# A change to a kernel

A Trainium2 kernel in raw Bass. Each change is traced through the code before it is run; then its result is given, and at the end why.

## The inputs

From the reference program:

~~~python
kernel_name = 'mk_seq_preln_d1_jaxref_r2_7b48f2'
_drawn_inputs = setup_inputs
def setup_inputs(seed: int=0):
    np.random.seed(seed)
    _w = jnp.asarray
    def _L0_attn_setup():
        import jax, jax.numpy as jnp
        import numpy as np
        D_MODEL = 512
        D_STATE = 128
        key = jax.random.key(seed)
        ks = jax.random.split(key, 16)
        dm, ds = (D_MODEL, D_STATE)
        def lin(kw, kb, out_f, in_f):
            bound = 1.0 / np.sqrt(in_f)
            W = jax.random.uniform(kw, (out_f, in_f), jnp.float32, -bound, bound)
            b = jax.random.uniform(kb, (out_f,), jnp.float32, -bound, bound)
            return (W, b)
        x = jax.random.normal(ks[0], (8, 1024, dm), jnp.float32)
        A = jax.random.normal(ks[1], (ds, ds), jnp.float32) * 0.05
        B_w, B_b = lin(ks[2], ks[3], ds, dm)
        C_w, C_b = lin(ks[4], ks[5], dm, ds)
        D_w, D_b = lin(ks[6], ks[7], dm, dm)
        s_w1, s_b1 = lin(ks[8], ks[9], dm // 2, dm)
        s_w2, s_b2 = lin(ks[10], ks[11], ds, dm // 2)
        g_w, g_b = lin(ks[12], ks[13], dm, dm)
        return {'x': x, 'A': A, 'B_w': B_w, 'B_b': B_b, 'C_w': C_w, 'C_b': C_b, 'D_w': D_w, 'D_b': D_b, 's_w1': s_w1, 's_b1': s_b1, 's_w2': s_w2, 's_b2': s_b2, 'g_w': g_w, 'g_b': g_b}
    _L0_attn_in = _L0_attn_setup()
    def _L0_ffn_setup():
        import jax, jax.numpy as jnp
        import numpy as np
        B, S, H, E = (2, 4096, 512, 8)
        SCALE = 0.5
        key = jax.random.key(seed)
        k1, k2 = jax.random.split(key)
        x = jax.random.normal(k1, (B, S, H), dtype=jnp.float32)
        gate_w = jax.random.normal(k2, (E, H), dtype=jnp.float32) * 0.02
        coeff = SCALE * (1.0 + 0.05 * jnp.arange(E, dtype=jnp.float32))
        expert_w = coeff[:, None, None] * jnp.eye(H, dtype=jnp.float32)
        return {'x': x, 'gate_w': gate_w, 'expert_w': expert_w}
    _L0_ffn_in = _L0_ffn_setup()
    _d = {'L0_attn_x': _L0_attn_in['x'], 'L0_attn_A': _L0_attn_in['A'], 'L0_attn_B_w': _L0_attn_in['B_w'], 'L0_attn_B_b': _L0_attn_in['B_b'], 'L0_attn_C_w': _L0_attn_in['C_w'], 'L0_attn_C_b': _L0_attn_in['C_b'], 'L0_attn_D_w': _L0_attn_in['D_w'], 'L0_attn_D_b': _L0_attn_in['D_b'], 'L0_attn_s_w1': _L0_attn_in['s_w1'], 'L0_attn_s_b1': _L0_attn_in['s_b1'], 'L0_attn_s_w2': _L0_attn_in['s_w2'], 'L0_attn_s_b2': _L0_attn_in['s_b2'], 'L0_attn_g_w': _L0_attn_in['g_w'], 'L0_attn_g_b': _L0_attn_in['g_b'], 'L0_ffn_gate_w': _L0_ffn_in['gate_w'], 'L0_ffn_expert_w': _L0_ffn_in['expert_w']}
    _x0 = _d['L0_attn_x']
    _d['L0_attn_x'] = jax.random.normal(jax.random.fold_in(jax.random.key(seed), 1), (2, 4096, 512), dtype=_x0.dtype)
    del _x0
    return _d
def setup_inputs(seed=0):
    import zlib
    import numpy as np
    out = dict(_drawn_inputs(seed))
    spreads = {}
    factors = {'L0_attn_B_b': 8.0,
     'L0_attn_D_b': 4.368,
     'L0_attn_s_w1': 6.165,
     'L0_attn_s_b1': 46.174,
     'L0_attn_s_w2': 6.0,
     'L0_attn_s_b2': 64.0,
     'L0_attn_g_b': 8.0}
    for name, (base, spread) in spreads.items():
        noise = np.random.default_rng([zlib.crc32(name.encode()), seed]).standard_normal(out[name].shape)
        drawn = base * np.exp(spread * noise) if base else spread * noise
        out[name] = jnp.asarray(drawn.astype(out[name].dtype))
    for name, factor in factors.items():
        out[name] = (out[name] * factor).astype(out[name].dtype)
    return out
~~~

## The kernel

This version passes the check below. Parts that the changes do not touch are left out, as marked.

~~~python
import concourse.bass as bass
from concourse import mybir
from contextlib import ExitStack
def preln_ssm_moe_kernel(nc, x, A, B_w, B_b, C_w, C_b, D_w, D_b, s_w1, s_b1, s_w2, s_b2, g_w, g_b,
                         gate_w, expert_w, out):
    f32, f32r, bf16, i32 = mybir.dt.float32, mybir.dt.float32r, mybir.dt.bfloat16, mybir.dt.int32
    ALU, ACT, AX = mybir.AluOpType, mybir.ActivationFunctionType, mybir.AxisListType
    P = 128
    NB, S, D = x.shape
    NS = A.shape[0]
    DH = s_w1.shape[0]
    E = expert_w.shape[0]
    KD, KH = D // P, DH // P
    EPS = 1e-5
    TB = 512
    SB = TB // NB
    NT = TB // P
    NBLK = NB * S // TB
    LASTB = NBLK - 1
    J = 2
    PAIRS = SB // J
    CW = PAIRS * NB
    CH = PAIRS // 2
    CHUNK = 2 * J
    LEVELS = [2 ** i for i in range((CH - 1).bit_length())]
    NSTEP = 3 + len(LEVELS) + 1
    POWERS = [1, J] + [CHUNK * o for o in LEVELS]
    RW = D + 4
    SHIFT, RSTD, TID, GAIN = D, D + 1, D + 2, D + 3
    REG = NB * S + P
    DUMMY = E * REG
    SLOTS = NB * S // P + E - 1
    OOB = NB * S
    RING = 3
    M = 4
    FULL = SLOTS // M
    EARLY = ((NBLK - 2) * TB // P - (E - 1)) // M
    FIRST = EARLY * M
    TABLE = max(FIRST, SLOTS - FIRST)
    SC_RANK, SC_COUNT, SC_TURN = 2 * NT * E, 3 * NT * E, 2 * P
    x_t = [x[n].rearrange("(b t p) d -> b p t d", t=SB // P, p=P) for n in range(NB)]
    out_rows = out.rearrange("n s d -> (n s) d")
    routed = nc.dram_tensor("routed_rows", (DUMMY + P, RW), f32, kind="Internal").ap()
    def wait(eng, sem, value):
        if not isinstance(value, int) or value > 0:
            eng.wait_ge(sem, value)
    with ExitStack() as keep:
        def psum(name):
            return keep.enter_context(nc.psum_tensor(name, [P, 512], f32))
        def sem(name):
            return keep.enter_context(nc.semaphore(name))
        def kb(name, shape, dt=f32):
            return keep.enter_context(nc.sbuf_tensor(name, shape, dt))
        Y = [psum(f"y{i}") for i in range(NT)]
        G, TP, SA, SC = psum("gates"), psum("turned"), psum("scan"), psum("scores")
        XT_BANKS = [SA, TP, SC, G]
        raw = kb("raw_weights", [P, RING, KD, D])
        ident = kb("ident", [P, P])
        tri, ones = kb("strictly_before", [P, P], bf16), kb("ones", [P, P], bf16)
# ... lines 60 to 64 left out
        xrow = [kb(f"x1_rows{q}", [P, NT, RW]) for q in range(2)]
        yb = kb("y_biased", [P, NT, D])
        x2T = kb("x1T_hi", [P, KD, 2 * P], f32r), kb("x1T_lo", [P, KD, 2 * P], f32r)
        scT = kb("scoresT", [2 * E, 2 * P])
        gateT = kb("gateT", [P, KD, 2, E], f32r)
# ... lines 70 to 88 left out
        upto, before, shift = kb("taken_upto", [1, E]), kb("taken_before", [1, E]), kb("taken_shift", [1, E])
# ... lines 90 to 97 left out
        with ExitStack() as main:
            def sb(name, shape, dt=f32):
                return main.enter_context(nc.sbuf_tensor(name, shape, dt))
            def pair(name, shape):
                return sb(name + "_hi", shape, f32r), sb(name + "_lo", shape, f32r)
# ... lines 103 to 105 left out
            AT = pair("A_powers", [P, len(POWERS), NS])
# ... lines 107 to 111 left out
            silu = sb("silu", [P, KH, TB])
            sT = pair("siluT", [P, KH, TB])
            sel = sb("select", [P, TB])
            z = sb("z", [P, J, PAIRS, NB])
            zp = pair("z_half", [P, CW])
            hT = pair("hT", [P, TB])
        with ExitStack() as later:
            We = [later.enter_context(nc.sbuf_tensor("expert" + h, [P, E, KD, D], f32r)) for h in ("_hi", "_lo")]
        first_of, last_of = (z[:, j].rearrange("p c n -> p (c n)") for j in range(J))
        middle, end = (z[:, J - 1].rearrange("p (c a) n -> p a c n", a=2)[:, a] for a in range(2))
        powT, powP = yb[:].rearrange("p t d -> p (t d)"), gate[:].rearrange("p t d -> p (t d)")
        raw_C, raw_A, raw_gate = powT[:, 10 * NS:14 * NS], powT[:, 14 * NS:15 * NS], powP[0:E, 8 * NS:8 * NS + D]
        S_ = {}
        for name in ("bias_loaded cols_loaded A_loaded s1_loaded aux_loaded xin_loaded consts_made consts2_made pad_made ident_made "
                     "bias_sum w_turned w_hi w_lo pow_psum pow_copied pow_hi pow_lo "
                     "gate_stats gate_mean gate_centred stats1 mv1_ready ve1_ready rstd1_ready neg1_ready shift1_ready xn_ready xT_psum xT_hi xT_lo "
                     "s1_psum s1_sig silu_ready silu_hi silu_lo bt_psum s2_psum sel_ready "
                     "scan_psum scan_part scan_sum scan_hi scan_lo down_psum h_sum h_hi h_lo u_ready carry_ready "
                     "g_psum g_sum gate_ready y_psum yb_ready gated x1_ready "
                     "stats2 mv2_ready ve2_ready rstd2_ready negm2_ready shift_ready gain_ready x2T_psum x2T_hi x2T_lo "
                     "scoresT_psum scoresT_ready scores_psum scores_ready top_ready sig_warm hit_ready cand_ready best_ready onehot_ready "
# ... lines 133 to 141 left out
        def counted_waits(eng, *waits):
            waits = [(sem, v if isinstance(v, int) else eng.to_reg(v)) for sem, v in waits]
            eng.wait_ge(S_["ident_made"], 1)
            for sem, v in waits:
                wait(eng, sem, v)
        def by_block(bank):
            return bank[:].rearrange("p (k t) -> p k t", k=KD)
        def token_order(t):
            return t[:].rearrange("p (n c j) -> p j c n", n=NB, j=J)
        JOBS = []
        for k in range(KD):
            JOBS.append(([(raw[:, 0, f, k * P:(k + 1) * P], f * P, P) for f in range(KH)], DH,
# ... lines 154 to 165 left out
        RAW_NEED = [32, 16, 16]
        PREP_BANKS, POW_BANK = Y[:NT - 1], Y[NT - 1]
        JOB_LOAD = ([(S_["s1_loaded"], 16)] * KD + [(raw_loaded[0], RAW_NEED[0])] * 2
# ... lines 169 to 173 left out
        PK = [1] + [2 ** i for i in range(1, POWERS[-1].bit_length() - 1)]
# ... lines 175 to 180 left out
        ROUNDS = [[("T", 1, 0, 0)], [("T", 2, 1, 1), ("P", 2, 1, 1)],
# ... lines 182 to 184 left out
        COPIED = [sum(len(done) for done in ROUNDS[:n]) for n in range(len(ROUNDS) + 1)]
        STAGES = [[("pow", 0), ("pow", 1), ("pow", 2), ("job", 0), ("pow", 3), ("job", 1), ("job", 2), ("pow", 4)]
# ... lines 187 to 190 left out
        EBANKS = [G] + Y
        NE = E * KD
        NEB = len(EBANKS)
        E_STEPS = [9, 12, 16, 18, 21, 28]
        POOL_PIECES = [0, 1, 2, 3, 4, 8, 9, 12, 15, 16, 17, 18, 22, 26]
        def by_pool(n):
            return n in POOL_PIECES
        def pool_count(n):
            return sum(map(by_pool, range(n)))
        def dve_count(n):
            return n - pool_count(n)
        def turn_bank(b, i):
            return SA if b == LASTB and i % 2 else TP
        block = keep.enter_context(nc.Block())
        def load_expert(eng, e):
            eng.dma_start(raw[:, e % RING], expert_w[e].rearrange("(f p) d -> p f d", p=P)
                          ).then_inc(raw_loaded[e % RING], 16)
        @block.sync
        def _(sp):
            def load_x(b):
                wait(sp, S_["xn_ready"], NT * b)
                for n in range(NB):
                    sp.dma_start(xin[:, 2 * n:2 * n + 2, :], x_t[n][b]).then_inc(S_["xin_loaded"], 16)
# ... lines 214 to 335 left out
            def body(b, q):
                if b > 0:
                    residual(b - 1, 1 - q)
                if b < LASTB:
                    rstd1(b + 1)
                if b >= 2:
                    scatter(b - 2, q)
                if b > 0:
                    rstd2(b - 1, 1 - q)
# ... lines 345 to 347 left out
            def experts(first, end):
                for n in filter(by_pool, range(first, end)):
                    pool.wait_ge(S_["expert_hi"], n + 1)
                    pool.wait_ge(S_["expert_full"], pool_count(n) + 1)
                    hi, lo = We[0][:, n // KD, n % KD, :], We[1][:, n // KD, n % KD, :]
                    nc.gpsimd.tensor_tensor(lo, lo.bitcast(f32), hi.bitcast(f32), ALU.subtract
                                            ).then_inc(S_["expert_lo_pool"], 1)
# ... lines 355 to 384 left out
        def _(act):
# ... lines 386 to 388 left out
            def prep(stage):
                for what, n in STAGES[stage]:
# ... lines 391 to 396 left out
                    else:
                        act.wait_ge(S_["w_turned"], n + 1)
                        nc.scalar.activation(JOBS[n][2][0], job_view(n), ACT.Copy).then_inc(S_["w_hi"], 1)
            def powers_hi():
                act.wait_ge(S_["pow_copied"], COPIED[-1])
                nc.scalar.activation(AT[0][:].rearrange("p k s -> p (k s)"), powT[:, 0:len(POWERS) * NS],
                                     ACT.Copy).then_inc(S_["pow_hi"], 1)
            prep(0)
            act.wait_ge(S_["cols_loaded"], 16 * (KH + 2))
            def tail_hi(b, i):
                act.wait_ge(S_["x2T_psum"], NT * b + i + 1)
                nc.scalar.activation(x2T[0][:, :, i % 2 * P:(i % 2 + 1) * P], by_block(turn_bank(b, i)), ACT.Copy
                                     ).then_inc(S_["x2T_hi"], 1)
            def scoresT(b, pair):
                act.wait_ge(S_["scoresT_psum"], 2 * b + pair + 1)
                nc.scalar.activation(scT[:], SC[0:2 * E, SC_TURN:], ACT.Copy).then_inc(S_["scoresT_ready"], 1)
            def gates(b, i):
                act.wait_ge(S_["g_sum"], NT * b + i + 1)
                nc.scalar.activation(gate[:, i, :], gate[:, i, :], ACT.Sigmoid).then_inc(S_["gate_ready"], 1)
            def normalise1(b, i):
                act.wait_ge(S_["shift1_ready"], b + 1)
                act.wait_ge(S_["xT_psum"], NT * b)
                nc.scalar.activation(xn[:, i, :], xin[:, i, :], ACT.Identity, bias=shift1[:, i:i + 1],
                                     scale=rs1[:, i:i + 1]).then_inc(S_["xn_ready"], 1)
            def body(b):
                tail = b > 0
                ahead = b < LASTB
                for i in range(NT):
                    act.wait_ge(S_["xT_psum"], NT * b + i + 1)
                    nc.scalar.activation(xT[0][:, :, i * P:(i + 1) * P], by_block(XT_BANKS[i]), ACT.Copy
                                         ).then_inc(S_["xT_hi"], 1)
                if not tail:
                    prep(1)
                for m in range(KH):
                    act.wait_ge(S_["s1_psum"], KH * b + m + 1)
                    wait(act, S_["silu_lo"], KH * (b - 1) + m + 1)
                    nc.scalar.activation(silu[:, m, :], (TP, G)[m][:], ACT.Sigmoid, bias=b1[:, m:m + 1]
                                         ).then_inc(S_["s1_sig"], 1)
                    if not tail:
                        prep(2 + m)
                    act.wait_ge(S_["silu_ready"], KH * b + m + 1)
                    nc.scalar.activation(sT[0][:, m, :], silu[:, m, :], ACT.Copy).then_inc(S_["silu_hi"], 1)
                if not tail:
                    prep(2 + KH)
                    powers_hi()
                act.wait_ge(S_["s2_psum"], b + 1)
                nc.scalar.activation(sel[:], SC[:], ACT.Sigmoid, bias=b2[:]).then_inc(S_["sel_ready"], 1)
                if tail:
                    tail_hi(b - 1, 0)
                    tail_hi(b - 1, 1)
                    scoresT(b - 1, 0)
                    tail_hi(b - 1, 2)
                if ahead:
                    normalise1(b + 1, 0)
                gates(b, 0)
                if tail:
                    tail_hi(b - 1, 3)
                if ahead:
                    normalise1(b + 1, 1)
                if tail:
                    scoresT(b - 1, 1)
                if ahead:
                    normalise1(b + 1, 2)
                gates(b, 1)
                if ahead:
                    normalise1(b + 1, 3)
                gates(b, 2)
                act.wait_ge(S_["h_sum"], b + 1)
                nc.scalar.activation(token_order(hT[0]), z[:], ACT.Copy).then_inc(S_["h_hi"], 1)
                gates(b, 3)
            for b in range(NBLK):
                body(b)
            def experts(first, end):
                for n in range(first, end):
                    act.wait_ge(S_["expert_turned"], n + 1)
                    nc.scalar.activation(We[0][:, n // KD, n % KD, :], EBANKS[n % NEB][:], ACT.Copy
                                         ).then_inc(S_["expert_hi"], 1)
                    if by_pool(n):
                        nc.scalar.activation(We[1][:, n // KD, n % KD, :].bitcast(f32), EBANKS[n % NEB][:], ACT.Copy
                                             ).then_inc(S_["expert_full"], 1)
                    if n % KD == KD - 1 and n // KD + RING < E:
                        load_expert(act, n // KD + RING)
# ... lines 479 to 514 left out
        def _(dve):
            def ln1_stats(b, i):
                if i == 0:
                    dve.wait_ge(S_["xin_loaded"], 16 * NB * (b + 1))
                nc.vector.bn_stats(st1[:, i, :], xin[:, i, :]).then_inc(S_["stats1"], 1)
            def ln1_mv(b):
                counted_waits(dve, (S_["stats1"], NT * (b + 1)), (S_["rstd1_ready"], b), (S_["neg1_ready"], b))
                for i in range(NT):
                    ins = nc.vector.bn_aggr(mv1[:, i, :], st1[:, i, :])
                ins.then_inc(S_["mv1_ready"], 1)
# ... lines 525 to 555 left out
            def split(hi, lo, src, n):
                dve.wait_ge(S_["scan_sum"], n)
                nc.vector.tensor_copy(hi, src).then_inc(S_["scan_hi"], 1)
                dve.wait_ge(S_["scan_hi"], n)
                nc.vector.tensor_tensor(lo, src, hi.bitcast(f32), ALU.subtract).then_inc(S_["scan_lo"], 1)
            def add_both(states, b, step, o):
                both = SA[:, 0:2 * (CH - o) * NB].rearrange("p (c h n) -> p h c n", h=2, n=NB)
                dve.wait_ge(S_["scan_psum"], (NSTEP - 1) * b + step)
                nc.vector.tensor_tensor(states, both[:, 0], states, ALU.add).then_inc(S_["scan_part"], 1)
                dve.wait_ge(S_["scan_part"], (NSTEP - 2) * b + step - 1)
                nc.vector.tensor_tensor(states, both[:, 1], states, ALU.add).then_inc(S_["scan_sum"], 1)
            def to_pairs(b):
                n = NSTEP * b + 2
                dve.wait_ge(S_["scan_psum"], (NSTEP - 1) * b + 1)
                nc.vector.tensor_tensor(last_of, SA[:, 0:CW], last_of, ALU.add).then_inc(S_["scan_sum"], 1)
                split(endp[:, :, 0, :], endp[:, :, 1, :], middle, n)
            def to_chunks(b):
                add_both(end, b, 2, 0)
                split(endp[:, :, 0, :], endp[:, :, 1, :], end, NSTEP * b + 3)
            def over(b, l):
                o = LEVELS[l]
                add_both(end[:, o:], b, 3 + l, o)
                split(endp[:, o:, 0, :], endp[:, o:, 1, :], end[:, o:], NSTEP * b + 4 + l)
            def to_middles(b):
                add_both(middle[:, 1:], b, NSTEP - 1, 1)
                split(zp[0][:], zp[1][:], last_of, NSTEP * (b + 1))
            def gate_sum(b, i):
                dve.wait_ge(S_["g_psum"], NT * b + i + 1)
                wait(dve, S_["gated"], NT * (b - 1) + i + 1)
                nc.vector.tensor_tensor(gate[:, i, :], G[:], bias_g[:], ALU.add).then_inc(S_["g_sum"], 1)
            def y_biased(b):
                dve.wait_ge(S_["bias_sum"], 1)
                for i in range(NT):
                    dve.wait_ge(S_["y_psum"], NT * b + i + 1)
                    wait(dve, S_["x1_ready"], NT * (b - 1) + i + 1)
                    nc.vector.tensor_tensor(yb[:, i, :], Y[i][:], bias_y[:], ALU.add).then_inc(S_["yb_ready"], 1)
            def ln2_stats(b, q, i):
                dve.wait_ge(S_["x1_ready"], NT * b + i + 1)
                nc.vector.bn_stats(st2[:, i, :], xrow[q][:, i, 0:D]).then_inc(S_["stats2"], 1)
            def ln2_mv(b):
                counted_waits(dve, (S_["stats2"], NT * (b + 1)), (S_["rstd2_ready"], b), (S_["negm2_ready"], b))
                for i in range(NT):
                    ins = nc.vector.bn_aggr(mv2[:, i, :], st2[:, i, :])
                ins.then_inc(S_["mv2_ready"], 1)
            def tail_lo(b, i):
                dve.wait_ge(S_["x2T_hi"], NT * b + i + 1)
                hi, lo = [h[:, :, i % 2 * P:(i % 2 + 1) * P] for h in x2T]
                nc.vector.tensor_tensor(lo, by_block(turn_bank(b, i)), hi.bitcast(f32), ALU.subtract
                                        ).then_inc(S_["x2T_lo"], 1)
            def choose(b):
                dve.wait_ge(S_["scores_psum"], 2 * b + 2)
                nc.vector.tensor_reduce(scores[:], SC[:, 0:SC_RANK].rearrange("p (t h e) -> p t e h", h=2, e=E),
                                        AX.X, ALU.add).then_inc(S_["scores_ready"], 1)
                dve.wait_ge(S_["scores_ready"], b + 1)
                nc.vector.tensor_reduce(top[:], scores[:], AX.X, ALU.max).then_inc(S_["top_ready"], 1)
                dve.wait_ge(S_["top_ready"], b + 1)
                nc.vector.tensor_tensor(hit[:], scores[:], top[:].unsqueeze(2).to_broadcast([P, NT, E]), ALU.is_ge
                                        ).then_inc(S_["hit_ready"], 1)
                dve.wait_ge(S_["hit_ready"], b + 1)
                nc.vector.scalar_tensor_tensor(cand[:], hit[:], -float(E), e_iota[:], ALU.mult, ALU.add
                                               ).then_inc(S_["cand_ready"], 1)
                dve.wait_ge(S_["cand_ready"], b + 1)
                nc.vector.tensor_reduce(best[:], cand[:], AX.X, ALU.min).then_inc(S_["best_ready"], 1)
                dve.wait_ge(S_["best_ready"], b + 1)
                nc.vector.tensor_tensor(onehot[:, 0:NT, :], cand[:], best[:].unsqueeze(2).to_broadcast([P, NT, E]),
                                        ALU.is_equal).then_inc(S_["onehot_ready"], 1)
# ... lines 622 to 640 left out
            def list_tiles(round_up):
                then(nc.vector.scalar_tensor_tensor(count[:], e_iota[0:1, 0, :], -float(REG), run[0:1, :],
                                                    ALU.mult, ALU.add))
                then(nc.vector.tensor_scalar(tiles_i[:], count[:], float(round_up), None, ALU.add))
                then(nc.vector.tensor_scalar(tiles_s[:], tiles_i[:], P.bit_length() - 1, None, ALU.arith_shift_right))
                then(nc.vector.tensor_copy(tiles_f[:], tiles_s[:]))
                then(nc.vector.tensor_tensor(tiles_f[:], tiles_f[:], taken[:, 0:E], ALU.subtract))
                then(nc.vector.tensor_tensor_scan(cum[:], tiles_f[:], zeros[:], 0.0, ALU.add, ALU.add))
# ... lines 649 to 652 left out
            def slot_experts(first, n):
                wide = [1, n, E]
                then(nc.vector.tensor_tensor(past[:, 0:n], slot_iota[:, 0:n].unsqueeze(2).to_broadcast(wide),
                                             cum[:].unsqueeze(1).to_broadcast(wide), ALU.is_ge))
                then(nc.vector.tensor_reduce(slot_e[:, 0:n], past[:, 0:n], AX.X, ALU.add))
                nc.vector.tensor_scalar(slot_expert[:, first:first + n], slot_e[:, 0:n], float(E - 1), float(D * KD),
                                        ALU.min, ALU.mult).then_inc(S_["expert_table"], 1)
# ... lines 660 to 678 left out
            def silu_product(b, m):
                dve.wait_ge(S_["s1_sig"], KH * b + m + 1)
                nc.vector.scalar_tensor_tensor(silu[:, m, :], (TP, G)[m][:], b1[:, m:m + 1], silu[:, m, :],
                                               ALU.add, ALU.mult).then_inc(S_["silu_ready"], 1)
            def u_in_pairs(b):
                dve.wait_ge(S_["sel_ready"], b + 1)
                dve.wait_ge(S_["bt_psum"], b + 1)
                for n in range(NB):
                    cols = slice(n * SB, (n + 1) * SB)
                    ins = nc.vector.scalar_tensor_tensor(
                        z[:, :, :, n].rearrange("p j c -> p c j"), SA[:, cols].rearrange("p (c j) -> p c j", j=J),
                        bB[:], sel[:, cols].rearrange("p (c j) -> p c j", j=J), ALU.add, ALU.mult)
                if b > 0:
                    ins.then_inc(S_["u_ready"], 1)
                    dve.wait_ge(S_["u_ready"], b)
                    dve.wait_ge(S_["carry_ready"], b)
                    ins = nc.vector.tensor_tensor(z[:, 0, 0, :], z[:, 0, 0, :], carried[:], ALU.add)
                ins.then_inc(S_["scan_sum"], 1)
                split(zp[0][:], zp[1][:], first_of, NSTEP * b + 1)
            def body(b, q, turn):
                tail, ahead = b > 0, b < LASTB
                old, oldq, oldturn = b - 1, 1 - q, turn - (1 - q)
# ... lines 701 to 729 left out
                u_in_pairs(b)
                if tail:
                    tail_lo(old, 0)
                else:
                    ln1_stats(b + 1, 0)
                    ln1_stats(b + 1, 1)
                to_pairs(b)
                if tail:
                    tail_lo(old, 1)
                else:
                    ln1_stats(b + 1, 2)
                    ln1_stats(b + 1, 3)
                    ln1_mv(b + 1)
                to_chunks(b)
                if tail:
                    ln2_stats(old, oldq, 2)
                over(b, 0)
                gate_sum(b, 0)
                over(b, 1)
                if tail:
                    tail_lo(old, 2)
                if not ahead:
                    list_tiles(0)
                over(b, 2)
                if tail:
# ... lines 755 to 764 left out
                    ln2_mv(old)
                if not ahead:
                    slot_experts(0, FIRST)
                gate_sum(b, 2)
                to_middles(b)
                if tail:
                    choose(old)
                dve.wait_ge(S_["down_psum"], b + 1)
                nc.vector.tensor_copy(carried[:], SA[:, CW - NB:CW]).then_inc(S_["carry_ready"], 1)
                nc.vector.tensor_tensor(first_of[:, NB:], SA[:, 0:CW - NB], first_of[:, NB:], ALU.add
                                        ).then_inc(S_["h_sum"], 1)
                if tail:
                    place(old, oldq, oldturn)
                gate_sum(b, 3)
                dve.wait_ge(S_["h_hi"], b + 1)
                nc.vector.tensor_tensor(token_order(hT[1]), z[:], token_order(hT[0]).bitcast(f32), ALU.subtract
                                        ).then_inc(S_["h_lo"], 1)
            dve.wait_ge(S_["cols_loaded"], 16 * (KH + 2))
            dve.wait_ge(S_["consts2_made"], 4)
            for b in range(NBLK):
                body(b, b % 2, b // 2)
            def experts(first, end):
                for n in filter(lambda n: not by_pool(n), range(first, end)):
                    dve.wait_ge(S_["expert_hi"], n + 1)
                    nc.vector.tensor_tensor(We[1][:, n // KD, n % KD, :], EBANKS[n % NEB][:],
                                            We[0][:, n // KD, n % KD, :].bitcast(f32), ALU.subtract
                                            ).then_inc(S_["expert_lo"], 1)
# ... lines 792 to 849 left out
        def _(pe):
            def mm3(dst, left, right, first=True, last=True):
                nc.tensor.matmul(dst, left[0], right[0], start=first, stop=False)
                nc.tensor.matmul(dst, left[0], right[1], start=False, stop=False)
                return nc.tensor.matmul(dst, left[1], right[0], start=False, stop=last)
# ... lines 855 to 879 left out
            def dense(dst, i, w, ks, closed):
                for k in ks:
                    ins = mm3(dst[:], [h[:, k, i * P:(i + 1) * P] for h in xT], [h[:, k, :] for h in w],
                              first=(k == 0), last=closed and k == KD - 1)
                return ins
            def gates(b, i, *ks):
                if 0 in ks and i > 0:
                    pe.wait_ge(S_["g_sum"], NT * b + i)
                ins = dense(G, i, GwT, ks, True)
                if KD - 1 in ks:
                    ins.then_inc(S_["g_psum"], 1)
            def y_dense(b, i, *ks):
                if 0 in ks:
                    wait(pe, S_["yb_ready"], NT * (b - 1) + i + 1)
                dense(Y[i], i, DwT, ks, False)
            def y_state(b):
                pe.wait_ge(S_["h_lo"], b + 1)
                for i in range(NT):
                    mm3(Y[i][:], [h[:, i * P:(i + 1) * P] for h in hT], [h[:] for h in CwT], first=False
                        ).then_inc(S_["y_psum"], 1)
            def tail_turn(b, q, i):
                pe.wait_ge(S_["x1_ready"], NT * b + i + 1)
                bank = turn_bank(b, i)
                if i > 0 and turn_bank(b, i - 1) is bank:
                    pe.wait_ge(S_["x2T_lo"], NT * b + i)
                elif i > 1:
                    pe.wait_ge(S_["x2T_lo"], NT * b + i - 1)
                for k in range(KD):
                    ins = nc.tensor.transpose(bank[:, k * P:(k + 1) * P], xrow[q][:, i, k * P:(k + 1) * P], ident[:])
                ins.then_inc(S_["x2T_psum"], 1)
            def tail_scores(b, pair):
                pe.wait_ge(S_["x2T_lo"], NT * b + 2 * pair + 2)
                hi, lo = x2T
                for k in range(KD):
                    if k == KD - 1:
                        for kl in range(KD):
                            nc.tensor.matmul(SC[0:E, SC_TURN:], gateT[:, kl, 0, :], lo[:, kl, :], start=False, stop=False)
                    ins = nc.tensor.matmul(SC[0:2 * E, SC_TURN:], gateT[:, k].rearrange("p h e -> p (h e)"), hi[:, k, :],
                                           start=(k == 0), stop=(k == KD - 1))
                ins.then_inc(S_["scoresT_psum"], 1)
            def tail_back(b, pair):
                counted_waits(pe, (S_["scoresT_ready"], 2 * b + pair + 1))
                for i in range(2):
                    at = (2 * pair + i) * 2 * E
                    ins = nc.tensor.transpose(SC[:, at:at + 2 * E], scT[:, i * P:(i + 1) * P], ident[0:2 * E, 0:2 * E])
                ins.then_inc(S_["scores_psum"], 1)
            def tail_ranks(b):
                pe.wait_ge(S_["onehot_ready"], b + 1)
                nc.tensor.matmul(SC[:, SC_RANK:SC_COUNT + E], tri[:], onehot[:].rearrange("p t e -> p (t e)"),
                                 start=True, stop=False)
                for i in range(1, NT + 1):
                    ins = nc.tensor.matmul(SC[:, SC_RANK + i * E:SC_COUNT + E], ones[:],
                                           onehot[:, 0:NT + 1 - i, :].rearrange("p t e -> p (t e)"),
                                           start=False, stop=(i == NT))
                ins.then_inc(S_["rank_psum"], 1)
            def power(k):
                return [h[:, POWERS.index(k), :] for h in AT]
            def pairs(b, step, counted):
                pe.wait_ge(S_["scan_lo"], NSTEP * b + step)
                mm3(SA[:, 0:CW], power(1), [h[:] for h in zp]).then_inc(counted, 1)
            def chunks(b, step, k, o):
                pe.wait_ge(S_["scan_lo"], NSTEP * b + step)
                before = endp[:, 0:CH - o].rearrange("p c h n -> p (c h n)")
                for h, a in enumerate(power(k)):
                    ins = nc.tensor.matmul(SA[:, 0:2 * (CH - o) * NB], a, before, start=(h == 0), stop=(h == 1))
                ins.then_inc(S_["scan_psum"], 1)
            def to_pairs(b):
                pairs(b, 1, S_["scan_psum"])
            def to_chunks(b):
                chunks(b, 2, J, 0)
            def over(b, l):
                chunks(b, 3 + l, CHUNK * LEVELS[l], LEVELS[l])
            def to_middles(b):
                chunks(b, NSTEP - 1, J, 1)
            def down(b):
                pairs(b, NSTEP, S_["down_psum"])
            def body(b, q):
                tail = b > 0
                free = ((S_["h_sum"], b), (S_["x2T_lo"], NT * (b - 1)), (S_["run_ready"], b - 1), (S_["g_sum"], NT * b))
                for i in range(NT):
                    pe.wait_ge(S_["xn_ready"], NT * b + i + 1)
                    wait(pe, *free[i])
                    for k in range(KD):
                        ins = nc.tensor.transpose(XT_BANKS[i][:, k * P:(k + 1) * P],
# ... lines 964 to 996 left out
                              first=(m == 0), last=(m == KH - 1))
                ins.then_inc(S_["s2_psum"], 1)
                y_dense(b, 0, 2, 3)
                y_dense(b, 1, 0, 1)
                if tail:
                    tail_turn(b - 1, 1 - q, 0)
                y_dense(b, 1, 2)
                if b == 0:
                    pe.wait_ge(S_["pow_lo"], 1)
                to_pairs(b)
                y_dense(b, 1, 3)
                gates(b, 0, 0)
                if tail:
                    tail_turn(b - 1, 1 - q, 1)
                gates(b, 0, 1)
                to_chunks(b)
                gates(b, 0, 2, 3)
                if tail:
                    tail_scores(b - 1, 0)
                over(b, 0)
                y_dense(b, 2, 0, 1)
                if tail:
                    tail_turn(b - 1, 1 - q, 2)
                    tail_back(b - 1, 0)
                over(b, 1)
                y_dense(b, 2, 2, 3)
                if tail:
                    tail_turn(b - 1, 1 - q, 3)
                gates(b, 1, 0)
                over(b, 2)
                gates(b, 1, 1, 2, 3)
                over(b, 3)
                y_dense(b, 3, 0, 1)
                if tail:
                    tail_scores(b - 1, 1)
                over(b, 4)
                y_dense(b, 3, 2)
                gates(b, 2, 0)
                if tail:
                    tail_back(b - 1, 1)
                over(b, 5)
                gates(b, 2, 1, 2, 3)
                to_middles(b)
                y_dense(b, 3, 3)
                gates(b, 3, 0)
                down(b)
                gates(b, 3, 1)
                if tail:
                    tail_ranks(b - 1)
                gates(b, 3, 2, 3)
            for b in range(NBLK):
                body(b, b % 2)
            def experts(first, end):
                for n in range(first, end):
                    e, k = n // KD, n % KD
                    pe.wait_ge(raw_loaded[e % RING], RAW_NEED[e % RING] + 16 * (e // RING + 1))
                    if n < NEB:
                        pe.wait_ge(*((S_["g_sum"], NT * NBLK), (S_["yb_ready"], NT * LASTB + n))[min(n, 1)])
                    elif n == NEB:
                        pe.wait_ge(S_["yb_ready"], NT * NBLK)
                    if n >= NEB and by_pool(n - NEB):
                        pe.wait_ge(S_["expert_full"], pool_count(n - NEB) + 1)
# ... lines 1059 to 1121 left out
_INS = ["x", "A", "B_w", "B_b", "C_w", "C_b", "D_w", "D_b", "s_w1", "s_b1", "s_w2", "s_b2", "g_w", "g_b"]
_NAMES = ["L0_attn_" + n for n in _INS] + ["L0_ffn_gate_w", "L0_ffn_expert_w"]
def kernel(**inputs):
# ... lines 1125 to 1129 left out
    for name in _NAMES:
        a = np.ascontiguousarray(inputs[name])
        arrays[name] = a
        args.append(nc.dram_tensor(name, a.shape, mybir.dt.from_np(a.dtype), kind="ExternalInput").ap())
    shape = arrays["L0_attn_x"].shape
    args.append(nc.dram_tensor("out", shape, mybir.dt.float32, kind="ExternalOutput").ap())
# ... lines 1136 to 1139 left out
~~~

## The check

Each version is built for the chip and then run in the instruction-level simulator with its race detector on. The run must end, and the outputs must be finite and agree with the reference within bounds. A version can fail by a data race, a semaphore race, a deadlock, NaN or inf, wrong values, a read of memory that it has not written, or a refusal by the build. The simulator fills memory that was never written with NaN and refuses most reads of bytes that still belong to an earlier tile.

## Change 1, to the kernel above

~~~diff
--- before.py
+++ after.py
@@ -53,7 +53,7 @@
             return keep.enter_context(nc.sbuf_tensor(name, shape, dt))
         Y = [psum(f"y{i}") for i in range(NT)]
         G, TP, SA, SC = psum("gates"), psum("turned"), psum("scan"), psum("scores")
-        XT_BANKS = [SA, TP, SC, G]
+        XT_BANKS = [SA, TP, G, SC]
         raw = kb("raw_weights", [P, RING, KD, D])
         ident = kb("ident", [P, P])
         tri, ones = kb("strictly_before", [P, P], bf16), kb("ones", [P, P], bf16)
@@ -113,8 +113,9 @@
             sT = pair("siluT", [P, KH, TB])
             sel = sb("select", [P, TB])
             z = sb("z", [P, J, PAIRS, NB])
-            zp = pair("z_half", [P, CW])
-            hT = pair("hT", [P, TB])
+            hT = pair("hT", [P, J, CW])
+            zp = [h[:, J - 1, :] for h in hT]
+            x2T_late = pair("x1T_late", [P, KD, 2 * P])
         with ExitStack() as later:
             We = [later.enter_context(nc.sbuf_tensor("expert" + h, [P, E, KD, D], f32r)) for h in ("_hi", "_lo")]
         first_of, last_of = (z[:, j].rearrange("p c n -> p (c n)") for j in range(J))
@@ -146,8 +147,11 @@
                 wait(eng, sem, v)
         def by_block(bank):
             return bank[:].rearrange("p (k t) -> p k t", k=KD)
-        def token_order(t):
-            return t[:].rearrange("p (n c j) -> p j c n", n=NB, j=J)
+        def state_tile(h, i):
+            c = PAIRS // NB
+            return h[:].rearrange("p j (c n) -> p n c j", n=NB)[:, i // NB, i % NB * c:(i % NB + 1) * c, :]
+        def turned_rows(b, i):
+            return x2T if b == LASTB or i < NT // 2 else x2T_late
         JOBS = []
         for k in range(KD):
             JOBS.append(([(raw[:, 0, f, k * P:(k + 1) * P], f * P, P) for f in range(KH)], DH,
@@ -200,7 +204,7 @@
         def dve_count(n):
             return n - pool_count(n)
         def turn_bank(b, i):
-            return SA if b == LASTB and i % 2 else TP
+            return (TP, SA if b == LASTB else Y[NT - 1])[i % 2]
         block = keep.enter_context(nc.Block())
         def load_expert(eng, e):
             eng.dma_start(raw[:, e % RING], expert_w[e].rearrange("(f p) d -> p f d", p=P)
@@ -405,7 +409,7 @@
             act.wait_ge(S_["cols_loaded"], 16 * (KH + 2))
             def tail_hi(b, i):
                 act.wait_ge(S_["x2T_psum"], NT * b + i + 1)
-                nc.scalar.activation(x2T[0][:, :, i % 2 * P:(i % 2 + 1) * P], by_block(turn_bank(b, i)), ACT.Copy
+                nc.scalar.activation(turned_rows(b, i)[0][:, :, i % 2 * P:(i % 2 + 1) * P], by_block(turn_bank(b, i)), ACT.Copy
                                      ).then_inc(S_["x2T_hi"], 1)
             def scoresT(b, pair):
                 act.wait_ge(S_["scoresT_psum"], 2 * b + pair + 1)
@@ -444,25 +448,25 @@
                 if tail:
                     tail_hi(b - 1, 0)
                     tail_hi(b - 1, 1)
-                    scoresT(b - 1, 0)
-                    tail_hi(b - 1, 2)
                 if ahead:
                     normalise1(b + 1, 0)
-                gates(b, 0)
-                if tail:
+                if tail:
+                    tail_hi(b - 1, 2)
                     tail_hi(b - 1, 3)
+                    scoresT(b - 1, 0)
                 if ahead:
                     normalise1(b + 1, 1)
-                if tail:
-                    scoresT(b - 1, 1)
+                gates(b, 0)
                 if ahead:
                     normalise1(b + 1, 2)
+                if tail:
+                    scoresT(b - 1, 1)
                 gates(b, 1)
                 if ahead:
                     normalise1(b + 1, 3)
                 gates(b, 2)
                 act.wait_ge(S_["h_sum"], b + 1)
-                nc.scalar.activation(token_order(hT[0]), z[:], ACT.Copy).then_inc(S_["h_hi"], 1)
+                nc.scalar.activation(hT[0][:, 0, :], first_of, ACT.Copy).then_inc(S_["h_hi"], 1)
                 gates(b, 3)
             for b in range(NBLK):
                 body(b)
@@ -578,7 +582,7 @@
                 split(endp[:, o:, 0, :], endp[:, o:, 1, :], end[:, o:], NSTEP * b + 4 + l)
             def to_middles(b):
                 add_both(middle[:, 1:], b, NSTEP - 1, 1)
-                split(zp[0][:], zp[1][:], last_of, NSTEP * (b + 1))
+                split(zp[0], zp[1], last_of, NSTEP * (b + 1))
             def gate_sum(b, i):
                 dve.wait_ge(S_["g_psum"], NT * b + i + 1)
                 wait(dve, S_["gated"], NT * (b - 1) + i + 1)
@@ -599,7 +603,7 @@
                 ins.then_inc(S_["mv2_ready"], 1)
             def tail_lo(b, i):
                 dve.wait_ge(S_["x2T_hi"], NT * b + i + 1)
-                hi, lo = [h[:, :, i % 2 * P:(i % 2 + 1) * P] for h in x2T]
+                hi, lo = [h[:, :, i % 2 * P:(i % 2 + 1) * P] for h in turned_rows(b, i)]
                 nc.vector.tensor_tensor(lo, by_block(turn_bank(b, i)), hi.bitcast(f32), ALU.subtract
                                         ).then_inc(S_["x2T_lo"], 1)
             def choose(b):
@@ -694,7 +698,7 @@
                     dve.wait_ge(S_["carry_ready"], b)
                     ins = nc.vector.tensor_tensor(z[:, 0, 0, :], z[:, 0, 0, :], carried[:], ALU.add)
                 ins.then_inc(S_["scan_sum"], 1)
-                split(zp[0][:], zp[1][:], first_of, NSTEP * b + 1)
+                split(zp[0], zp[1], first_of, NSTEP * b + 1)
             def body(b, q, turn):
                 tail, ahead = b > 0, b < LASTB
                 old, oldq, oldturn = b - 1, 1 - q, turn - (1 - q)
@@ -730,24 +734,23 @@
                 u_in_pairs(b)
                 if tail:
                     tail_lo(old, 0)
+                    tail_lo(old, 1)
                 else:
                     ln1_stats(b + 1, 0)
                     ln1_stats(b + 1, 1)
                 to_pairs(b)
                 if tail:
-                    tail_lo(old, 1)
+                    ln2_stats(old, oldq, 2)
                 else:
                     ln1_stats(b + 1, 2)
                     ln1_stats(b + 1, 3)
                     ln1_mv(b + 1)
                 to_chunks(b)
-                if tail:
-                    ln2_stats(old, oldq, 2)
                 over(b, 0)
+                if tail:
+                    tail_lo(old, 2)
+                over(b, 1)
                 gate_sum(b, 0)
-                over(b, 1)
-                if tail:
-                    tail_lo(old, 2)
                 if not ahead:
                     list_tiles(0)
                 over(b, 2)
@@ -765,20 +768,20 @@
                     ln2_mv(old)
                 if not ahead:
                     slot_experts(0, FIRST)
+                to_middles(b)
                 gate_sum(b, 2)
-                to_middles(b)
-                if tail:
-                    choose(old)
                 dve.wait_ge(S_["down_psum"], b + 1)
                 nc.vector.tensor_copy(carried[:], SA[:, CW - NB:CW]).then_inc(S_["carry_ready"], 1)
                 nc.vector.tensor_tensor(first_of[:, NB:], SA[:, 0:CW - NB], first_of[:, NB:], ALU.add
                                         ).then_inc(S_["h_sum"], 1)
                 if tail:
+                    choose(old)
+                dve.wait_ge(S_["h_hi"], b + 1)
+                nc.vector.tensor_tensor(hT[1][:, 0, :], first_of, hT[0][:, 0, :].bitcast(f32), ALU.subtract
+                                        ).then_inc(S_["h_lo"], 1)
+                if tail:
                     place(old, oldq, oldturn)
                 gate_sum(b, 3)
-                dve.wait_ge(S_["h_hi"], b + 1)
-                nc.vector.tensor_tensor(token_order(hT[1]), z[:], token_order(hT[0]).bitcast(f32), ALU.subtract
-                                        ).then_inc(S_["h_lo"], 1)
             dve.wait_ge(S_["cols_loaded"], 16 * (KH + 2))
             dve.wait_ge(S_["consts2_made"], 4)
             for b in range(NBLK):
@@ -891,32 +894,42 @@
             def y_dense(b, i, *ks):
                 if 0 in ks:
                     wait(pe, S_["yb_ready"], NT * (b - 1) + i + 1)
+                    if i == NT - 1:
+                        wait(pe, S_["x2T_lo"], NT * b)
                 dense(Y[i], i, DwT, ks, False)
             def y_state(b):
                 pe.wait_ge(S_["h_lo"], b + 1)
                 for i in range(NT):
-                    mm3(Y[i][:], [h[:, i * P:(i + 1) * P] for h in hT], [h[:] for h in CwT], first=False
+                    mm3(Y[i][:], [state_tile(h, i) for h in hT], [h[:] for h in CwT], first=False
                         ).then_inc(S_["y_psum"], 1)
-            def tail_turn(b, q, i):
+            def tail_turn(b, q, i, between=None):
                 pe.wait_ge(S_["x1_ready"], NT * b + i + 1)
-                bank = turn_bank(b, i)
-                if i > 0 and turn_bank(b, i - 1) is bank:
-                    pe.wait_ge(S_["x2T_lo"], NT * b + i)
+                if i == 1 and b < LASTB:
+                    pe.wait_ge(S_["yb_ready"], NT * (b + 1))
                 elif i > 1:
                     pe.wait_ge(S_["x2T_lo"], NT * b + i - 1)
                 for k in range(KD):
-                    ins = nc.tensor.transpose(bank[:, k * P:(k + 1) * P], xrow[q][:, i, k * P:(k + 1) * P], ident[:])
-                ins.then_inc(S_["x2T_psum"], 1)
+                    ins = nc.tensor.transpose(turn_bank(b, i)[:, k * P:(k + 1) * P], xrow[q][:, i, k * P:(k + 1) * P], ident[:])
+                    if k == KD - 1:
+                        ins.then_inc(S_["x2T_psum"], 1)
+                    if between:
+                        score_product(b, 0, (i - NT // 2) * KD + k)
+            SCORE_ORDER = [(0, k) for k in range(KD - 1)] + [(1, k) for k in range(KD)] + [(0, KD - 1)]
+            def score_product(b, pair, n):
+                a, k = SCORE_ORDER[n]
+                if n == 0:
+                    pe.wait_ge(S_["x2T_lo"], NT * b + 2 * pair + 2)
+                part = turned_rows(b, 2 * pair)[a][:, k, :]
+                if a:
+                    nc.tensor.matmul(SC[0:E, SC_TURN:], gateT[:, k, 0, :], part, start=False, stop=False)
+                else:
+                    ins = nc.tensor.matmul(SC[0:2 * E, SC_TURN:], gateT[:, k].rearrange("p h e -> p (h e)"), part,
+                                           start=(n == 0), stop=(k == KD - 1))
+                    if k == KD - 1:
+                        ins.then_inc(S_["scoresT_psum"], 1)
             def tail_scores(b, pair):
-                pe.wait_ge(S_["x2T_lo"], NT * b + 2 * pair + 2)
-                hi, lo = x2T
-                for k in range(KD):
-                    if k == KD - 1:
-                        for kl in range(KD):
-                            nc.tensor.matmul(SC[0:E, SC_TURN:], gateT[:, kl, 0, :], lo[:, kl, :], start=False, stop=False)
-                    ins = nc.tensor.matmul(SC[0:2 * E, SC_TURN:], gateT[:, k].rearrange("p h e -> p (h e)"), hi[:, k, :],
-                                           start=(k == 0), stop=(k == KD - 1))
-                ins.then_inc(S_["scoresT_psum"], 1)
+                for n in range(2 * KD):
+                    score_product(b, pair, n)
             def tail_back(b, pair):
                 counted_waits(pe, (S_["scoresT_ready"], 2 * b + pair + 1))
                 for i in range(2):
@@ -936,7 +949,7 @@
                 return [h[:, POWERS.index(k), :] for h in AT]
             def pairs(b, step, counted):
                 pe.wait_ge(S_["scan_lo"], NSTEP * b + step)
-                mm3(SA[:, 0:CW], power(1), [h[:] for h in zp]).then_inc(counted, 1)
+                mm3(SA[:, 0:CW], power(1), zp).then_inc(counted, 1)
             def chunks(b, step, k, o):
                 pe.wait_ge(S_["scan_lo"], NSTEP * b + step)
                 before = endp[:, 0:CH - o].rearrange("p c h n -> p (c h n)")
@@ -955,7 +968,7 @@
                 pairs(b, NSTEP, S_["down_psum"])
             def body(b, q):
                 tail = b > 0
-                free = ((S_["h_sum"], b), (S_["x2T_lo"], NT * (b - 1)), (S_["run_ready"], b - 1), (S_["g_sum"], NT * b))
+                free = ((S_["h_sum"], b), (S_["x2T_lo"], NT * (b - 1)), (S_["g_sum"], NT * b), (S_["run_ready"], b - 1))
                 for i in range(NT):
                     pe.wait_ge(S_["xn_ready"], NT * b + i + 1)
                     wait(pe, *free[i])
@@ -997,53 +1010,47 @@
                               first=(m == 0), last=(m == KH - 1))
                 ins.then_inc(S_["s2_psum"], 1)
                 y_dense(b, 0, 2, 3)
+                if tail:
+                    tail_turn(b - 1, 1 - q, 0)
+                    tail_turn(b - 1, 1 - q, 1)
                 y_dense(b, 1, 0, 1)
-                if tail:
-                    tail_turn(b - 1, 1 - q, 0)
-                y_dense(b, 1, 2)
                 if b == 0:
                     pe.wait_ge(S_["pow_lo"], 1)
                 to_pairs(b)
-                y_dense(b, 1, 3)
+                y_dense(b, 1, 2, 3)
                 gates(b, 0, 0)
-                if tail:
-                    tail_turn(b - 1, 1 - q, 1)
-                gates(b, 0, 1)
                 to_chunks(b)
-                gates(b, 0, 2, 3)
-                if tail:
-                    tail_scores(b - 1, 0)
+                if tail:
+                    tail_turn(b - 1, 1 - q, 2, True)
+                gates(b, 0, 1, 2)
                 over(b, 0)
-                y_dense(b, 2, 0, 1)
-                if tail:
-                    tail_turn(b - 1, 1 - q, 2)
+                if tail:
+                    tail_turn(b - 1, 1 - q, 3, True)
+                gates(b, 0, 3)
+                y_dense(b, 2, 0)
+                over(b, 1)
+                y_dense(b, 2, 1, 2, 3)
+                over(b, 2)
+                gates(b, 1, 0, 1, 2)
+                over(b, 3)
+                gates(b, 1, 3)
+                if tail:
+                    tail_scores(b - 1, 1)
                     tail_back(b - 1, 0)
-                over(b, 1)
-                y_dense(b, 2, 2, 3)
-                if tail:
-                    tail_turn(b - 1, 1 - q, 3)
-                gates(b, 1, 0)
-                over(b, 2)
-                gates(b, 1, 1, 2, 3)
-                over(b, 3)
+                over(b, 4)
                 y_dense(b, 3, 0, 1)
-                if tail:
-                    tail_scores(b - 1, 1)
-                over(b, 4)
-                y_dense(b, 3, 2)
-                gates(b, 2, 0)
                 if tail:
                     tail_back(b - 1, 1)
                 over(b, 5)
-                gates(b, 2, 1, 2, 3)
+                gates(b, 2, 0, 1, 2)
                 to_middles(b)
-                y_dense(b, 3, 3)
-                gates(b, 3, 0)
+                gates(b, 2, 3)
+                y_dense(b, 3, 2, 3)
                 down(b)
-                gates(b, 3, 1)
+                gates(b, 3, 0, 1, 2)
                 if tail:
                     tail_ranks(b - 1)
-                gates(b, 3, 2, 3)
+                gates(b, 3, 3)
             for b in range(NBLK):
                 body(b, b % 2)
             def experts(first, end):
~~~

### Trace

1. Hunks in order.
- `XT_BANKS`: the third and fourth turned tiles swap banks G and SC.
- `zp` becomes `hT[:, J - 1, :]`, with `hT` now [P, 2, 256]. `x2T_late` is new: 4096 B per half.
- `token_order` goes; `state_tile` and `turned_rows` come in.
- `turn_bank`: odd tiles use Y[3], or SA in the last block.
- ACT: `tail_hi` uses `turned_rows`; tail pieces and gates are reordered; `h_hi` copies only `first_of`.
- DVE: `split` targets, `tail_lo`, `gate_sum`, `choose`, `place` and `h_lo` are reordered.
- PE: `y_dense` gains an `x2T_lo` wait; `y_state` uses `state_tile`; `tail_turn` gets new waits and interleaved score products; `tail_scores` is rebuilt; `free` is swapped to match `XT_BANKS`; the body is reordered.

2. XT_BANKS: do the waits follow the banks? Tile 2 in G waits `(S_["g_sum"], NT * b)`; at b=1 that is 4, so all four readers of G are done. Tile 3 in SC waits `(S_["run_ready"], b - 1)`; at b=2 that is 1, and `place` is partly left out. Banks and waits moved together. The next user of SC comes after the s1 products, and the next user of G is the second of them; the products are left out.

3. hT layout: SB=256, PAIRS=128, CW=256. `state_tile` has c=64 and gives [P, 64, 2] with steps 2 and 256. For i=3 that is n=1, pairs 64 to 127, so the tokens are 128 + 2c' + j, with c' counted from the start of the slice, in the order of the old `(n c j)` tile. The partition stays in dim 0 and there are 128 columns. The bases start element-aligned. The Trainium skill does not say that a stationary operand must be one run, so this stays a small risk of refusal.

4. Can the first `split(zp...)` of block b overwrite hT while `y_state(b-1)` reads it? `u_in_pairs(b)` waits `sel_ready`, which follows `s2_psum` of block b. The calls of `y_state` and of `y_dense(b, 0, 0, 1)` are left out, but `y_dense(b, 0, ...)` waits `yb_ready`, which needs `y_state(b-1)`, and its second half stands right after s2. The TensorEngine page of the Trainium skill says that matmuls complete in program order. If the first half stands before s2, the write is ordered after the read. Within a block, `to_middles` leaves the final `last_of` split in hT[:, 1]; ACT and DVE add hT[:, 0] after `h_sum`; `y_state` waits `h_lo`. Every byte has a writer before its read.

5. Bank Y[3] for turns: `tail_turn(b, q, 1)` waits `yb_ready` at NT*(b+1), so `y_biased(b)` has read Y[3]. Tile 3 waits `x2T_lo` NT*b+2, so `tail_lo(b, 1)` is done with it. `y_dense(b, 3, 0, 1)` waits `x2T_lo` NT*b, which is all four of the previous tail. With b=1 these values are 4, 2 and 4. Tile 2 waits `x2T_lo` NT*b+1 before it rewrites TP. For the last block, tile 1 in SA has no wait, as its old branch had none for a different bank. Y[3] holds.

6. x2T: pair 0 stays in `x2T` and pair 1 goes to `x2T_late`, so `tail_hi(b-1, 2)` need not wait for the pair 0 products. In the last block both use `x2T`; that call order is left out.

7. The score products: `SCORE_ORDER` has 3+4+1=8 entries; turn 2 issues n=0..3 and turn 3 issues n=4..7. n=0 carries start, n=7 carries stop and the increment. SC receives no other start between those. The x2T_lo wait for n=0 is met by `tail_lo(old, 1)`, which DVE runs before `to_pairs`. No cycle here.

8. Now pair 1. The removed order on PE was `tail_scores(b - 1, 0)`, `tail_back(b - 1, 0)`, then `tail_scores(b - 1, 1)`. `tail_back` opens with `counted_waits(pe, (S_["scoresT_ready"], 2 * b + pair + 1))`, so pair 1 could enter SC only after ACT had copied pair 0 out. The new order is `over(b, 3)`, `gates(b, 1, 3)`, `tail_scores(b - 1, 1)`, then `tail_back(b - 1, 0)`. What now keeps pair 1 off `SC[0:2 * E, SC_TURN:]` until ACT has read pair 0?

9. In body b=1 (tail block 0), `score_product(0, 1, 0)` waits only `x2T_lo` ≥ 0+2+2 = 4. The fourth `x2T_lo` needs the fourth `x2T_hi`, from `tail_hi(0, 3)`. ACT's new order is `tail_hi(b - 1, 2)`, `tail_hi(b - 1, 3)`, `scoresT(b - 1, 0)`. So the wait proves that ACT finished `tail_hi` 3, the instruction before the copy of SC, and nothing about the copy itself.

10. Does another PE wait close it? `gates(b, 1, 0)` waits `g_sum` 5, a DVE count from `gate_sum(b, 0)`, which depends on `g_psum` and on `gated` of the old block. `over(b, 1)` to `over(b, 3)` wait `scan_lo`, also DVE. In the printed lines DVE depends on ACT there only through `x2T_hi` and, earlier, through counts such as `sel_ready`. DVE lines 755 to 764 are left out, but nothing printed makes them wait on `scoresT_ready`. So ACT's read of SC by `scoresT(0, 0)` and PE's start=True write of the same columns by `tail_scores(0, 1)` are unordered.

11. The other side: `scT` is one buffer, `scT = kb("scoresT", [2 * E, 2 * P])`, and every `scoresT` writes `scT[:]`. `scoresT(b - 1, 1)` waits `scoresT_psum` ≥ 2, which PE raises at the end of `tail_scores(0, 1)`, now before `tail_back(0, 0)` reads scT. ACT waits for no PE count after those transposes: between its two `scoresT` calls stand `normalise1` and `gates(b, 0)`, needing `xT_psum`, `shift1_ready` and `g_sum`. `tail_back(0, 0)` requires `scoresT_ready` ≥ 1, and the second copy may already be writing. So a write of scT also runs unordered against PE's reads of pair 0. If pair 1 arrived first, tiles 0 and 1 would take the expert scores of tiles 2 and 3.

12. Remaining places. DVE: `to_middles`, `gate_sum(b, 2)`, then `down_psum`; PE issues `gates(b, 2, 3)` before `down`, so it makes progress. `tail_ranks` waits `onehot_ready` from `choose`, now before `place`; `h_lo` waits `h_hi`, which ACT reaches after `gates(b, 2)`. No cycle shows. Space grows by 8192 B less 2048 B of zp in `main`; the total cannot be formed from the printed lines.

13. Weighing: the faults of steps 9 and 11 need no unseen line and recur in every block with a tail, from b=1. The detector looks at ordering, so benign timing would not hide them. The PSUM one also falls under the bank rule in the Trainium skill's PSUM page: TensorE writing and ScalarE reading one bank and quadrant. A refusal over the strided stationary operand is only possible. The forecast is a data race, on the SC bank or on scT.

Verdict before the run: it fails with a data race (chance of passing: 5 in 100).

### Result

The version was refused by the build.

~~~text
AssertionError: matmul: the stationary operand (lhsT) lowers to [[512, 128], [2, 64], [256, 2]], which must be a [K, M] pattern with exactly one free dimension (got 3 dims including the partition dim); slice or rearrange lhsT so its free dims merge (the compiler back end: "RHS AP can only have one free dimension")
  line 1055, in _: body(b, b % 2)
  line 980, in body: y_state(b - 1)
  line 903, in y_state: mm3(Y[i][:], [state_tile(h, i) for h in hT], [h[:] for h in CwT], first=False
  line 855, in mm3: nc.tensor.matmul(dst, left[0], right[0], start=first, stop=False)
~~~

## Trying a fix

Step 3 named this operand but passed it as a small risk. The message gives it as [[512, 128], [2, 64], [256, 2]]: the partitions, then 64 pairs at step 2 and two parities at step 256. The change set this off by storing `hT` as [P, J, CW]: parity outermost, so pair and parity cannot merge. A repair needs one step from token to token; this one keeps `zp` as a view of `hT`. Storing (pair, parity, sequence) puts token 2c + j of sequence n at column 2(2c + j) + n, one dimension of 128 at step 2. The strided half then falls to the moving operand and the elementwise writes. Steps 9 and 11 leave a second fault: pair 1 enters `SC` ahead of `tail_back(b - 1, 0)`; restoring that order mends it.

~~~diff
--- before.py
+++ after.py
@@ -114,6 +114,7 @@
             sel = sb("select", [P, TB])
             z = sb("z", [P, J, PAIRS, NB])
-            hT = pair("hT", [P, J, CW])
-            zp = [h[:, J - 1, :] for h in hT]
+            hT = pair("hT", [P, TB])
+            h_half = [[h[:].rearrange("p (c j n) -> p j c n", n=NB, j=J)[:, j] for h in hT] for j in range(J)]
+            zp = h_half[J - 1]
             x2T_late = pair("x1T_late", [P, KD, 2 * P])
         with ExitStack() as later:
@@ -149,6 +150,5 @@
             return bank[:].rearrange("p (k t) -> p k t", k=KD)
         def state_tile(h, i):
-            c = PAIRS // NB
-            return h[:].rearrange("p j (c n) -> p n c j", n=NB)[:, i // NB, i % NB * c:(i % NB + 1) * c, :]
+            return h[:].rearrange("p (s n) -> p n s", n=NB)[:, i // NB, i % NB * P:(i % NB + 1) * P]
         def turned_rows(b, i):
             return x2T if b == LASTB or i < NT // 2 else x2T_late
@@ -467,5 +467,5 @@
                 gates(b, 2)
                 act.wait_ge(S_["h_sum"], b + 1)
-                nc.scalar.activation(hT[0][:, 0, :], first_of, ACT.Copy).then_inc(S_["h_hi"], 1)
+                nc.scalar.activation(h_half[0][0], z[:, 0], ACT.Copy).then_inc(S_["h_hi"], 1)
                 gates(b, 3)
             for b in range(NBLK):
@@ -583,5 +583,5 @@
             def to_middles(b):
                 add_both(middle[:, 1:], b, NSTEP - 1, 1)
-                split(zp[0], zp[1], last_of, NSTEP * (b + 1))
+                split(zp[0], zp[1], z[:, J - 1], NSTEP * (b + 1))
             def gate_sum(b, i):
                 dve.wait_ge(S_["g_psum"], NT * b + i + 1)
@@ -699,5 +699,5 @@
                     ins = nc.vector.tensor_tensor(z[:, 0, 0, :], z[:, 0, 0, :], carried[:], ALU.add)
                 ins.then_inc(S_["scan_sum"], 1)
-                split(zp[0], zp[1], first_of, NSTEP * b + 1)
+                split(zp[0], zp[1], z[:, 0], NSTEP * b + 1)
             def body(b, q, turn):
                 tail, ahead = b > 0, b < LASTB
@@ -778,5 +778,5 @@
                     choose(old)
                 dve.wait_ge(S_["h_hi"], b + 1)
-                nc.vector.tensor_tensor(hT[1][:, 0, :], first_of, hT[0][:, 0, :].bitcast(f32), ALU.subtract
+                nc.vector.tensor_tensor(h_half[0][1], z[:, 0], h_half[0][0].bitcast(f32), ALU.subtract
                                         ).then_inc(S_["h_lo"], 1)
                 if tail:
@@ -950,5 +950,5 @@
             def pairs(b, step, counted):
                 pe.wait_ge(S_["scan_lo"], NSTEP * b + step)
-                mm3(SA[:, 0:CW], power(1), zp).then_inc(counted, 1)
+                mm3(SA[:, 0:CW].rearrange("p (c n) -> p c n", n=NB), power(1), zp).then_inc(counted, 1)
             def chunks(b, step, k, o):
                 pe.wait_ge(S_["scan_lo"], NSTEP * b + step)
@@ -1036,6 +1036,6 @@
                 gates(b, 1, 3)
                 if tail:
+                    tail_back(b - 1, 0)
                     tail_scores(b - 1, 1)
-                    tail_back(b - 1, 0)
                 over(b, 4)
                 y_dense(b, 3, 0, 1)
~~~

The stationary slice now has one free dimension, and every half of `hT` keeps its writer and its size of 512 columns. `tail_back(b - 1, 0)` waits for ACT's copy before pair 1 enters `SC`, and the second copy waits for a count raised after those transposes. New risks are the moving operand `zp`, with steps 4 and 1, and the stationary step of 2. The space for `x2T_late` and the left-out tail order remain open. Passing is more likely than not. Chance of passing: 70 in 100.

The patched version passed the check.

The pass confirms that the build takes the new view and that the check finds no race in the patched order; the patched version was not run on a chip. The patch cures the refusal for the check and keeps `zp` as a view of `hT`. It gives up the unit-step moving operand, and pair 1's products now wait for ACT's copy of pair 0. No run tested that swap alone.

## Why change 1 failed

The deciding rule comes from the builder's message: a stationary operand has exactly one free dimension. Two dimensions with counts above 1 merge only if the outer step equals the inner step times the inner count. In the order that `state_tile` gives them, the failing layout had pair step 2 against 256 × 2 = 512. The patched one has pair step 4 against 2 × 2. Before the change, `h[:, i * P:(i + 1) * P]` cut one run from a token-ordered `[P, TB]` tile.

On a chip. The build refuses this version, so no program exists and nothing reaches a chip.

The trace in hindsight. Step 3 had the right pattern, "[P, 64, 2] with steps 2 and 256", but never made the merge test and left "a small risk of refusal". The old slice `h[:, i * P:(i + 1) * P]` was the visible hint that this operand had lost its single column step.

Step 13 then ranked a possible refusal below the race. A refusal is met before anything runs and holds on every schedule.

Steps 8 to 11 argue a race on `SC` and `scT`. No run shows it, because the build stopped first, but the printed order supports it. For `SC` the argument still rests on the left-out DVE lines 755 to 764, as step 10 notes, so the words "need no unseen line" in step 13 hold only for `scT`.

To carry over. When a layout change turns a matmul's lhsT into a multi-dimensional view, work out its [step, count] list and check that the free dimensions merge into one (for counts above 1, outer step equal to inner step times inner count). The builder's message requires exactly one for the stationary operand.
